# LoRA-merged attention block followed by a magnitude-masked gated feed-forward layer

A Trainium2 kernel in raw Bass, and a series of changes to it. Each change is traced through the code, then its result is given.

A prologue merges the LoRA terms into four weight matrices, splits each into high and low float32r parts, and prepares batch 0. `per_batch` then runs `body` over four batches: TensorE forms scores and projections in PSUM, ScalarE takes exponentials and high parts, VectorE takes maxima, low parts and layer-norm statistics, and GpSimd sums probabilities. The residual rows of batches 0 to 2 are stored to `x2_dram` and later reloaded into `y`, while the last batch's rows stay in place in `x_res`. `per_block` then runs the gated feed-forward over four slices of its width, adding each down product into `y`. Every engine has its own instruction stream, buffers share fixed SBUF offsets, and hand-counted semaphores such as `pj_ready` and `pj_done` order producers and consumers.

## The inputs

The reference program's inputs, by name, type and shape:

~~~text
L0_attn_x: float32 [4, 512, 512]
L0_attn_Wq: float32 [512, 512]
L0_attn_bq: float32 [512]
L0_attn_Bq: float32 [16, 512]
L0_attn_Aq: float32 [512, 16]
L0_attn_Wk: float32 [512, 512]
L0_attn_bk: float32 [512]
L0_attn_Bk: float32 [16, 512]
L0_attn_Ak: float32 [512, 16]
L0_attn_Wv: float32 [512, 512]
L0_attn_bv: float32 [512]
L0_attn_Bv: float32 [16, 512]
L0_attn_Av: float32 [512, 16]
L0_attn_Wo: float32 [512, 512]
L0_attn_bo: float32 [512]
L0_attn_Bo: float32 [16, 512]
L0_attn_Ao: float32 [512, 16]
L0_ffn_w_gate: float32 [512, 2048]
L0_ffn_w_up: float32 [512, 2048]
L0_ffn_w_down: float32 [2048, 512]
~~~

## The kernel

This version passes the check below. Parts that the changes do not touch are left out, as marked.

~~~python
from contextlib import ExitStack
import concourse.bass as bass
import concourse.mybir as mybir
P = 128
F32 = mybir.dt.float32
F32R = mybir.dt.float32r
BF16 = mybir.dt.bfloat16
ALU = mybir.AluOpType
ACT = mybir.ActivationFunctionType
AX = mybir.AxisListType
BATCHES, L, D = 4, 512, 512
HEADS, HD, RANK = 16, 32, 16
FF = 2048
KT = D // P
TT = L // P
KK = L // P
GH = P // HD
GROUPS = HEADS // GH
NT = BATCHES * TT
J = 4
SB = FF // (J * P)
LORA = 8.0 / RANK
SCALE = HD ** -0.5
EPS = 1e-5
STACK = 3 * HD
UNITS = KK * GH
LAST = BATCHES - 1
PJ_LN, PJ_V, PJ_O = TT, TT, TT
AT_LN = 0
AT_Q0 = AT_LN + PJ_LN
AT_V = AT_Q0 + 2
AT_Q1 = AT_V + PJ_V
AT_Q = (AT_Q0, AT_Q1, AT_Q1 + 2)
PJ_START = AT_Q1 + 4
PJ_BODY = 2 * GROUPS + PJ_LN + PJ_V + PJ_O
STACK_DMAS = 16 * 3 * GH
M_AFTER = [0] + [1] * 14 + [2]
LN_AFTER = {12: 2, 13: 3}
STATS_AFTER, NORMALISE_AFTER = ((8, 9, 10), (4, 5, 6)), (14, 10)
def pj_use(what, slot=0):
    if what in ("q", "k"):
        return (0, 6, 8, 10)[slot] + (what == "k")
    return {"ln": 2, "v": 12, "o": 16}[what]
def block_kernel(nc, x, wqkvo, lora_b, lora_a, bias_cols, bo_rows, w_gu, w_down, out):
    x2_dram = nc.dram_tensor("x2_dram", [NT, P, D], F32, kind="Internal").ap()
    x2_flat = x2_dram.rearrange("t p d -> (t p d)")
    x_rows = x.rearrange("p t d -> p (t d)")
    w_gu_rows = w_gu.rearrange("p s j a n -> p (s j a n)")
    w_down_rows = w_down.rearrange("p s j d -> p (s j d)")
    start = -(-nc.sbuf_base // 64) * 64
    with ExitStack() as ctx:
        def sb(name, at_kb, shape, dt=F32):
            return nc.alloc_sbuf_tensor_at(name, [P] + shape, dt, offset=start + int(at_kb * 1024))
        def sem(name):
            return ctx.enter_context(nc.semaphore(name))
        w_hi = [sb(f"w_hi_{n}", 16 * i, [KT, D], F32R) for i, n in enumerate("qkvo")]
        w_lo = [sb(f"w_lo_{n}", 16 * i + 8, [KT, D], F32R) for i, n in enumerate("qkvo")]
        w_raw = [sb(f"w_raw_{n}", 16 * i + 8, [KT, D]) for i, n in enumerate("qkvo")]
        xnT_hi = sb("xnT_hi", 64, [KT, L], F32R)
        xnT_lo = sb("xnT_lo", 72, [KT, L], F32R)
        qk_parts = sb("qk_parts", 80, [4, L], F32R)
        Q_HI, Q_LO, K_LO, K_HI = range(4)
        qk_parts1 = sb("qk_parts1", 128, [4, L], F32R)
        x_in = sb("x_in", 88, [2, D])
        y = sb("y", 64, [NT, D])
        x_res = y[:, LAST * TT:, :]
        probs = sb("probs", 96, [2, GH, L])
        oT_hi = sb("oT_hi", 96, [GROUPS, L], F32R)
        oT_lo = sb("oT_lo", 104, [GROUPS, L], F32R)
        x_first = sb("x_first", 96, [TT, D])
        p_sum = sb("p_sum", 112, [GH, L])
        v_sb = sb("v_sb", 120, [KK, D])
        o_raw = sb("o_raw", 128, [GROUPS, L])
        recip = sb("recip", 136, [L])
        bo_sb = sb("bo_sb", 138, [D])
        stacks = [sb(f"stack{g}", 140 + 16 * g, [2, GH, L], F32R) for g in range(GROUPS)]
        lora_stack = sb("lora_stack", 172, [2, 4, D], F32R)
        lora_raw = sb("lora_raw", 188, [2, 4, D])
        ident = sb("ident", 204, [P])
        row_max = sb("row_max", 204.5, [P], F32R)
        stats = sb("stats", 205, [4, 6])
        mv = sb("mv", 205.25, [TT, 2])
        rstd = sb("rstd", 205.5, [TT])
        neg_half = sb("neg_half", 205.75, [TT])
        var_eps = sb("var_eps", 206, [TT])
        neg_max = sb("neg_max", 206.25, [2, UNITS])
        bias = sb("bias", 206.5, [3, KT])
        ones = sb("ones", 206.75, [HD])
        gu_hi = sb("gu_hi", 0, [J, 2, KT * P], F32R)
        gu_lo = sb("gu_lo", 16, [J, 2, KT * P], F32R)
        gu_raw = sb("gu_raw", 16, [J, 2, KT * P])
        dn_hi = sb("dn_hi", 32, [J, D], F32R)
        dn_lo = sb("dn_lo", 40, [J, D], F32R)
        dn_raw = sb("dn_raw", 40, [J, D])
        h = sb("h", 48, [J, L])
        h_abs = sb("h_abs", 56, [J, L])
        hT_hi = sb("hT_hi", 96, [J, L], F32R)
        hT_lo = sb("hT_lo", 104, [J, L], F32R)
        silu = sb("silu", 112, [2, L])
        pair_max = sb("pair_max", 116, [2, L])
        pair_min = sb("pair_min", 120, [2, L])
        first_wins = sb("first_wins", 124, [2, L], BF16)
        both_01 = sb("both_01", 126, [L], BF16)
        both_23 = sb("both_23", 127, [L], BF16)
        tilt = sb("tilt", 130, [L], BF16)
        wins_up = sb("wins_up", 126, [2, L], BF16)
        wins_down = sb("wins_down", 128, [2, L], BF16)
        xn2 = sb("xn2", 132, [TT, D])
        xn2T_hi = sb("xn2T_hi", 140, [KT, NT * P], F32R)
        xn2T_lo = sb("xn2T_lo", 172, [KT, NT * P], F32R)
        banks = [ctx.enter_context(nc.psum_tensor(f"bank{i}", [P, 512], F32)) for i in range(8)]
        ps_s, ps_m, ps_pj, ps_o, ps_sum = banks[0:2], banks[2:4], banks[4:6], banks[6], banks[7]
# ... lines 113 to 120 left out
        lora_hi, lora_lo = sem("lora_hi"), [sem(f"lora_lo{half}") for half in range(2)]
        stats_step, var_ready, rstd_ready = sem("stats_step"), sem("var_ready"), sem("rstd_ready")
        w_hi_done, w_lo_done = [[sem(f"w_{part}_done_{n}") for n in "qkvo"] for part in ("hi", "lo")]
        x_in_loaded = [sem(f"x_in_loaded{i}") for i in range(2)]
        xn_ready = sem("xn_ready")
        pj_ready, pj_done = sem("pj_ready"), sem("pj_done")
        xnT_hi_done, qk_hi_done = sem("xnT_hi_done"), sem("qk_hi_done")
        stack_loaded = [sem(f"stack_loaded{g}") for g in range(GROUPS)]
        row_loaded = sem("row_loaded")
        m_ready, m_done = sem("m_ready"), sem("m_done")
        maxT_ready, maxT_done = sem("maxT_ready"), sem("maxT_done")
        s_ready, exp_done = sem("s_ready"), sem("exp_done")
        pv_done, psum_added = sem("pv_done"), sem("psum_added")
        sum_ready, recip_done, o_raw_done = sem("sum_ready"), sem("recip_done"), sem("o_raw_done")
        oT_hi_done, oT_lo_done = sem("oT_hi_done"), sem("oT_lo_done")
        x_res_loaded = sem("x_res_loaded")
        x_res_ready = sem("x_res_ready")
        x2_stored = [sem(f"x2_stored{i}") for i in range(2)]
        gu_loaded = [sem(f"gu_loaded{j}") for j in range(J)]
        dn_loaded = sem("dn_loaded")
        ffw_hi, ffw_lo = sem("ffw_hi"), sem("ffw_lo")
        x2_back = [sem(f"x2_back{c}") for c in range(LAST)]
        stats2_step, var2_ready, rstd2_ready = sem("stats2_step"), sem("var2_ready"), sem("rstd2_ready")
        xn2_ready, xn2T_ready = sem("xn2_ready"), sem("xn2T_ready")
        xn2T_hi_done, xn2T_done = sem("xn2T_hi_done"), sem("xn2T_done")
        gate_ready, up_ready = sem("gate_ready"), sem("up_ready")
        silu_done, h_ready, abs_done = sem("silu_done"), sem("h_ready"), sem("abs_done")
        mask_step, h_kept = sem("mask_step"), sem("h_kept")
        hT_hi_done, hT_lo_done = sem("hT_hi_done"), sem("hT_lo_done")
        down_ready, y_done = sem("down_ready"), sem("y_done")
        out_stored = sem("out_stored")
        def per_batch(body, eng, loop):
            body(0, True, False)
            with loop(1, LAST) as b:
                body(b, False, False)
            body(LAST, False, True)
        def per_block(step, loop):
            step(0, True, False)
            with loop(1, SB - 1) as s:
                step(s, False, False)
            step(SB - 1, False, True)
        def split_lora_lo(eng, ops, half):
            for side, copy in enumerate((2, 1)):
                eng.wait_ge(lora_hi, 2 * half + side + 1)
                if half and side:
                    eng.wait_ge(lora_lo[1], 1)
                rows, ms = slice(copy * HD, (copy + 1) * HD), slice(2 * half, 2 * half + 2)
                ops.tensor_tensor(lora_stack[rows, side, ms], lora_raw[rows, side, ms],
                                  lora_stack[rows, side, ms].bitcast(F32), ALU.subtract).then_inc(lora_lo[half], 1)
        def next_group(slot, b):
            return (slot + 1, b) if slot < GROUPS - 1 else (0, b + 1)
        def pj(b, what, slot=0, t=0):
            n = pj_use(what, slot)
            if isinstance(b, int) and b == LAST and what == "o":
                n = 2
            return PJ_START + PJ_BODY * b + n + t, (n + t) % 2
        block = ctx.enter_context(nc.Block())
        @block.sync
        def _(sp):
# ... lines 180 to 189 left out
            sp.dma_start(bo_sb[:], bo_rows).then_inc(bo_loaded, 16)
            def held(value):
                return value if isinstance(value, int) else sp.snap(value)
            def stack(g, split, parts=qk_parts):
                sp.wait_ge(pj_done, split)
                for j in range(GH):
                    for row, (of_q, of_k) in enumerate(((Q_HI, K_HI), (Q_HI, K_LO), (Q_LO, K_HI))):
                        sp.dma_start(stacks[g][row * HD:(row + 1) * HD, :, j, :].bitcast(F32),
                                     parts[j * HD:(j + 1) * HD, of_q:of_k + 1:of_k - of_q, :].bitcast(F32))\
                          .then_inc(stack_loaded[g], 16)
            def load_x_in(b, t, transposed):
                at = held(((b + 1) * TT + t) * D)
                sp.wait_ge(pj_ready, transposed)
                sp.dma_start(x_in[:, t % 2, :], x_rows[:, bass.ds(at, D)]).then_inc(x_in_loaded[t % 2], 16)
            for g in range(3):
                if g == 1:
                    for t in range(2):
                        load_x_in(0, t, AT_LN + TT)
                stack(g, AT_Q[g] + 2, qk_parts1 if g == 1 else qk_parts)
            def body(b, first, last):
                for slot in range(GROUPS):
                    if not last and slot == 0:
                        if not first:
                            sp.wait_ge(x2_stored[0], held(16 * b))
                        for t in range(2 if first else 0, TT):
                            load_x_in(b, t, held(pj(b, "ln", 0, t - 2)[0] + 1) if t >= 2 else
                                      held(pj(b - 1, "ln", 0, t + 2)[0] + 1))
                    if slot == (0 if last else 3):
                        transposed = held(pj(b - last, "ln", 0, TT - 1)[0] + 1)
                        at, stored = held(b * TT * D), held(16 * b)
                        sp.wait_ge(pj_ready, transposed)
                        if not first:
                            for i in range(2):
                                sp.wait_ge(x2_stored[i], stored)
                        sp.dma_start(x_res.rearrange("p t d -> p (t d)"), x_rows[:, bass.ds(at, TT * D)]).then_inc(x_res_loaded, 16)
                    if slot == 0 or not last:
                        stack((slot + 3) % GROUPS, held(pj(b, "k", slot)[0] + 1))
                    if last and slot == 1:
                        sp.wait_ge(pj_ready, pj(b, "k", 0)[0] + 1)
                        for j in range(J):
                            sp.dma_start(gu_raw[:, j], w_gu[:, 0, j]).then_inc(gu_loaded[j], 16)
                        sp.dma_start(dn_raw[:], w_down[:, 0]).then_inc(dn_loaded, 16)
                        sp.wait_ge(stack_loaded[3], STACK_DMAS * BATCHES)
                        for c in range(BATCHES - 1):
                            sp.dma_start(y[:, c * TT:(c + 1) * TT, :],
                                         x2_dram[c * TT:(c + 1) * TT].rearrange("t p d -> p t d")).then_inc(x2_back[c], 16)
                if not last:
                    for i in range(2):
                        computed, at = held(pj(b, "o", 0, 2 * i + 1)[0] + 1), held((b * TT + 2 * i) * P * D)
                        sp.wait_ge(pj_done, computed)
                        sp.dma_start(x2_flat[bass.ds(at, 2 * P * D)].rearrange("(t p d) -> p t d", t=2, p=P),
                                     x_res[:, 2 * i:2 * i + 2, :]).then_inc(x2_stored[i], 16)
            per_batch(body, sp, sp.Fori)
            def block_step(s, first, last):
                if not first:
                    done, at = held(16 * s), held(s * J * D)
                    sp.wait_ge(down_ready, done)
                    sp.dma_start(dn_raw[:].rearrange("p j d -> p (j d)"), w_down_rows[:, bass.ds(at, J * D)]).then_inc(dn_loaded, 16)
                if not last:
                    for j in range(J):
                        done, at = held(16 * s + 12 + j + 1), held(((s + 1) * J + j) * 2 * KT * P)
                        sp.wait_ge(up_ready, done)
                        sp.dma_start(gu_raw[:, j].rearrange("p a n -> p (a n)"), w_gu_rows[:, bass.ds(at, 2 * KT * P)]).then_inc(gu_loaded[j], 16)
            per_block(block_step, sp.Fori)
            for c in range(BATCHES):
                sp.wait_ge(y_done, NT * (SB - 1) + TT * (c + 1))
                sp.dma_start(out[:, c * TT:(c + 1) * TT, :], y[:, c * TT:(c + 1) * TT, :]).then_inc(out_stored, 16)
            sp.wait_ge(out_stored, 16 * BATCHES)
        @block.tensor
        def _(pe):
            def three(dst, a_hi, a_lo, b_hi, b_lo, first, last):
                nc.tensor.matmul(dst, a_hi, b_hi, start=first, stop=False)
                nc.tensor.matmul(dst, a_hi, b_lo, start=False, stop=False)
                return nc.tensor.matmul(dst, a_lo, b_hi, start=False, stop=last)
            def pj_free(use):
                if not isinstance(use, int) or use >= 2:
                    pe.wait_ge(pj_done, use - 1)
            def project_q(m, g, use, bank, tiles=range(KT)):
                if 0 in tiles:
                    pj_free(use)
                for c in tiles:
                    last = three(ps_pj[bank][:], w_hi[m][:, c, g * P:(g + 1) * P], w_lo[m][:, c, g * P:(g + 1) * P],
                                 xnT_hi[:, c, :], xnT_lo[:, c, :], c == 0, c == KT - 1)
                if KT - 1 in tiles:
                    last.then_inc(pj_ready, 1)
            def project_v(t, use, bank):
                pj_free(use)
                for c in range(KT):
                    last = three(ps_pj[bank][:], xnT_hi[:, c, t * P:(t + 1) * P], xnT_lo[:, c, t * P:(t + 1) * P],
                                 w_hi[2][:, c, :], w_lo[2][:, c, :], c == 0, c == KT - 1)
                last.then_inc(pj_ready, 1)
            def transpose_x(t, use, bank):
                pj_free(use)
                for c in range(KT):
                    last = nc.tensor.transpose(ps_pj[bank][:, c * P:(c + 1) * P], x_in[:, t % 2, c * P:(c + 1) * P], ident[:])
                last.then_inc(pj_ready, 1)
            def maxima_tile(g, u, n):
                j, t = u // TT, u % TT
                if not isinstance(n, int) or n >= 2:
                    pe.wait_ge(m_done, n - 1)
                nc.tensor.matmul(ps_m[u % 2][:], stacks[g][0:STACK, 0, j, t * P:(t + 1) * P], stacks[g][0:STACK, 1, j, :],
                                 start=True, stop=True).then_inc(m_ready, 1)
            def transpose_max(group):
                pe.wait_ge(m_done, UNITS * (group + 1))
                if not isinstance(group, int) or group >= 2:
                    pe.wait_ge(recip_done, group - 1)
                nc.tensor.transpose(ps_sum[0:UNITS, 0:P], neg_max_of(group), ident[:]).then_inc(maxT_ready, 1)
            def neg_max_of(group):
                return neg_max[:, GPAR[0], :]
            GPAR = [0]
            def lora(uses):
                for n in uses:
                    m, c = n // KT, n % KT
                    if n >= len(ps_lora):
                        pe.wait_ge(lora_done, n - len(ps_lora) + 1)
                    pe.wait_ge(lora_lo[m // 2], 2)
                    nc.tensor.matmul(ps_lora[n % len(ps_lora)][:], lora_stack[0:STACK, 0, m, c * P:(c + 1) * P],
                                     lora_stack[0:STACK, 1, m, :],
                                     start=True, stop=True).then_inc(lora_ready, 1)
# ... lines 309 to 335 left out
            def body(b, first, last):
# ... lines 337 to 394 left out
                for t in range(TT):
# ... lines 396 to 400 left out
                    last_mm.then_inc(pj_ready, 1)
            def weigh(b, slot, group, kt):
                pe.wait_ge(exp_done, UNITS * group + GH * (kt + 1))
                if kt == 0:
                    if not isinstance(group, int) or group >= 1:
# ... lines 406 to 415 left out
            def transpose_xn2(c):
                for t in range(TT):
                    if c == 0 and t == 0:
                        pe.wait_ge(pj_done, pj(LAST, "o", 0, TT - 1)[0] + 1)
                    if c >= 3:
                        pe.wait_ge(y_done, TT * (c - 3) + t + 1)
                    pe.wait_ge(xn2_ready, TT * c + t + 1)
                    for k in range(KT):
                        mm = nc.tensor.transpose(ps_y[t][:, k * P:(k + 1) * P], xn2[:, t, k * P:(k + 1) * P], ident[:])
                    mm.then_inc(xn2T_ready, 1)
            def down(q, s, c):
                if c == 0:
                    pe.wait_ge(ffw_lo, 5 * s + 5)
                pe.wait_ge(hT_lo_done, q + 1)
                pe.wait_ge(hT_hi_done, q + 1)
                for t in range(TT):
                    if not isinstance(q, int) or q >= 1:
                        pe.wait_ge(y_done, TT * (q - 1) + t + 1)
                    for j in range(J):
                        mm = three(ps_y[t][:], hT_hi[:, j, t * P:(t + 1) * P], hT_lo[:, j, t * P:(t + 1) * P],
                                   dn_hi[:, j, :], dn_lo[:, j, :], j == 0, j == J - 1)
                    mm.then_inc(down_ready, 1)
            transpose_xn2(0)
            def block_step(s, first, last):
                for c in range(BATCHES):
# ... lines 441 to 457 left out
                    if first and c >= 1:
                        pe.wait_ge(xn2T_done, min(TT * (c + 2), NT))
                    if c:
                        down(q - 1, s, c - 1)
                    elif not first:
                        down(q - 1, s - 1, BATCHES - 1)
            per_block(block_step, pe.Fori)
            down(NT - 1, SB - 1, BATCHES - 1)
        @block.gpsimd
        def _(pool):
# ... lines 468 to 473 left out
            nc.gpsimd.affine_select(out=ident[:], in_=ident[:], compare_op=ALU.not_equal, fill=1.0, base=0,
                                    pattern=[[-1, P]], channel_multiplier=1).then_inc(consts_ready, 1)
            def inverse_deviation(n, at):
                pool.wait_ge(var_ready, n + 1)
                nc.gpsimd.tensor_tensor(rstd[:, at], var_eps[:, at], neg_half[:, at], ALU.pow).then_inc(rstd_ready, 1)
            def weight_lo(m):
                for c in range(KT):
                    pool.wait_ge(w_hi_done[m], c + 1)
                    nc.gpsimd.tensor_tensor(w_lo[m][:, c], w_raw[m][:, c], w_hi[m][:, c].bitcast(F32), ALU.subtract)\
                      .then_inc(w_lo_done[m], 1)
            for g in range(GROUPS):
                pool.wait_ge(consts_ready, 3 + g)
                nc.gpsimd.memset(stacks[g][STACK:STACK + 1, 1, :, :].bitcast(F32), 1.0).then_inc(consts_ready, 1)
            pool.wait_ge(consts_ready, 3 + GROUPS)
            inverse_deviation(0, slice(0, TT))
            pool.wait_ge(rstd_ready, 1)
            split_lora_lo(pool, nc.gpsimd, 1)
            pool.wait_ge(lora_lo[1], 2)
            weight_lo(0)
            weight_lo(2)
            weight_lo(3)
            def body(b, first, last):
                for slot in range(GROUPS):
                    group = GROUPS * b + slot
                    for kt in range(1, KK - 1):
                        if slot < 2 and not last and kt == 2:
                            inverse_deviation(2 * b + slot + 1, slice(2 * slot, 2 * slot + 2))
                        for j in range(GH):
                            pool.wait_ge(exp_done, UNITS * group + GH * kt + j + 1)
                            if kt == 1:
                                if not isinstance(group, int) or group >= 1:
                                    pool.wait_ge(sum_ready, group)
                                a = probs[:, 0, j, :]
                            else:
                                pool.wait_ge(psum_added, 2 * GH * group + GH * (kt - 2) + j + 1)
                                a = p_sum[:, j, :]
                            nc.gpsimd.tensor_tensor(p_sum[:, j, :], a, probs[:, kt % 2, j, :], ALU.add).then_inc(psum_added, 1)
                if first:
                    pool.wait_ge(bo_loaded, 16)
                pool.wait_ge(x_res_loaded, 16 * (b + 1))
                for t in range(TT):
                    nc.gpsimd.tensor_tensor(x_res[:, t, :], x_res[:, t, :], bo_sb[:], ALU.add).then_inc(x_res_ready, 1)
            per_batch(body, pool, pool.Fori)
            def split_gu(s, j):
                pool.wait_ge(ffw_hi, 5 * s + j + 1)
                nc.gpsimd.tensor_tensor(gu_lo[:, j], gu_raw[:, j], gu_hi[:, j].bitcast(F32), ALU.subtract).then_inc(ffw_lo, 1)
            def split_dn(s):
                pool.wait_ge(ffw_hi, 5 * s + 5)
                nc.gpsimd.tensor_tensor(dn_lo[:], dn_raw[:], dn_hi[:].bitcast(F32), ALU.subtract).then_inc(ffw_lo, 1)
            def pow2(c):
                pool.wait_ge(var2_ready, c + 1)
                nc.gpsimd.tensor_tensor(rstd[:, 0:TT], var_eps[:, 0:TT], neg_half[:, 0:TT], ALU.pow).then_inc(rstd2_ready, 1)
            for j in range(J):
                split_gu(0, j)
            pow2(0)
            split_dn(0)
            for c in range(1, BATCHES):
                pow2(c)
            def block_step(s, first, last):
                if not first:
                    split_dn(s)
                if not last:
                    for j in range(J):
                        split_gu(s + 1, j)
            per_block(block_step, pool.Fori)
        @block.scalar
        def _(act):
            def hi_of(dst, src, bias_col=None):
                if bias_col is None:
                    return nc.scalar.activation(dst, src, ACT.Copy)
                return nc.scalar.activation(dst, src, ACT.Identity, bias=bias_col)
            def xnT_part(t, use, bank):
                act.wait_ge(pj_ready, use + 1)
                hi_of(xnT_hi[:, :, t * P:(t + 1) * P],
                      ps_pj[bank][:].rearrange("p (c n) -> p c n", c=KT)).then_inc(xnT_hi_done, 1)
            def qk_part(m, g, use, bank, parts=qk_parts):
                act.wait_ge(pj_ready, use + 1)
                hi_of(parts[:, (Q_HI, K_HI)[m], :], ps_pj[bank][:], bias[:, m, g:g + 1]).then_inc(qk_hi_done, 1)
            def max_row(slot, group):
                act.wait_ge(maxT_ready, group + 1)
                if not isinstance(group, int) or group >= 1:
                    act.wait_ge(row_loaded, 16 * group)
                hi_of(row_max[0:UNITS, :], ps_sum[0:UNITS, 0:P]).then_inc(maxT_done, 1)
                act.wait_ge(maxT_done, group + 1)
                act.dma_start(stacks[slot][STACK:STACK + 1, 0, :, :].bitcast(F32), row_max[0:UNITS, :].bitcast(F32))\
                   .then_inc(row_loaded, 16)
            def weight_hi(m):
                for c in range(KT):
                    act.wait_ge(lora_done, KT * m + c + 1)
                    hi_of(w_hi[m][:, c], w_raw[m][:, c]).then_inc(w_hi_done[m], 1)
# ... lines 564 to 582 left out
            def body(b, first, last):
                for slot in range(GROUPS):
# ... lines 585 to 587 left out
                    for u in range(UNITS):
# ... lines 589 to 591 left out
                        if not (first and slot == 0 and kt < 2):
                            if j == 0:
                                act.wait_ge(pv_done, KK * group + kt - 1)
                            if kt == 1:
                                if j == 0:
                                    act.wait_ge(sum_ready, group)
                            else:
                                act.wait_ge(psum_added, 2 * GH * group + (j + 1 if kt else j + 1 - GH))
                        nc.scalar.activation(probs[:, kt % 2, j, :], ps_s[u % 2][:], ACT.Exp, scale=SCALE).then_inc(exp_done, 1)
                        if slot == 1 and not last and u in LN_AFTER:
                            xnT_part(LN_AFTER[u], *pj(b, "ln", 0, LN_AFTER[u]))
                    if maxima:
                        max_row(nslot, group + 1)
                    if slot == 0 or not last:
                        prev = (slot + 2) % GROUPS
                        act.wait_ge(stack_loaded[prev], STACK_DMAS * (b + (1 if slot < 2 else 2)))
                        qk_part(0, (slot + 3) % GROUPS, *pj(b, "q", slot))
                        qk_part(1, (slot + 3) % GROUPS, *pj(b, "k", slot))
# ... lines 610 to 617 left out
            def gu_hi_part(s, j):
                act.wait_ge(gu_loaded[j], 16 * (s + 1))
                hi_of(gu_hi[:, j], gu_raw[:, j]).then_inc(ffw_hi, 1)
            def dn_hi_part(s):
                act.wait_ge(dn_loaded, 16 * (s + 1))
                hi_of(dn_hi[:], dn_raw[:]).then_inc(ffw_hi, 1)
            def ffn_weights(s):
                for j in range(J):
                    gu_hi_part(s, j)
                dn_hi_part(s)
            per_batch(body, act, act.Fori)
            def xn2T_part(c):
                for t in range(TT):
                    act.wait_ge(xn2T_ready, TT * c + t + 1)
                    hi_of(xn2T_hi[:, :, c * L + t * P:c * L + (t + 1) * P],
                          ps_y[t][:].rearrange("p (c n) -> p c n", c=KT)).then_inc(xn2T_hi_done, 1)
# ... lines 634 to 637 left out
                    def gate(j):
                        n = J * q + j
                        act.wait_ge(gate_ready, n + 1)
                        if not first or n >= 2:
                            act.wait_ge(h_ready, n - 1)
                        nc.scalar.activation(silu[:, j % 2, :], ps_gate[j % 2][:], ACT.Silu).then_inc(silu_done, 1)
                    def size(j):
                        act.wait_ge(h_ready, J * q + j + 1)
                        if not first or c >= 1:
                            act.wait_ge(mask_step, 10 * (q - 1) + 3)
                        nc.scalar.activation(h_abs[:, j, :], h[:, j, :], ACT.Abs).then_inc(abs_done, 1)
# ... lines 649 to 672 left out
        def _(dve):
            def statistics(src, step, var_sem, loaded, count, tiles=range(TT), arrived=16):
                n = len(tiles)
                dve.wait_ge(loaded, arrived)
                for t in tiles:
                    nc.vector.bn_stats(stats[:, t, :], src(t)).then_inc(step, 1)
                for i, t in enumerate(tiles):
                    dve.wait_ge(step, count + i + 1)
                    nc.vector.bn_aggr(mv[:, t, :], stats[:, t, :]).then_inc(step, 1)
                dve.wait_ge(step, count + 2 * n)
                at = slice(tiles[0], tiles[0] + n)
                nc.vector.tensor_scalar(var_eps[:, at], mv[:, at, 1], EPS, None, ALU.add).then_inc(var_sem, 1)
            def normalise(dst, src, mean, r):
                return nc.vector.tensor_scalar(dst, src, mean, r, ALU.subtract, ALU.mult)
            def xnT_part(t, use, bank, n):
                dve.wait_ge(xnT_hi_done, n + 1)
                nc.vector.tensor_tensor(xnT_lo[:, :, t * P:(t + 1) * P],
                                        ps_pj[bank][:].rearrange("p (c n) -> p c n", c=KT),
                                        xnT_hi[:, :, t * P:(t + 1) * P].bitcast(F32), ALU.subtract).then_inc(pj_done, 1)
            def qk_part(m, g, bank, n, parts=qk_parts):
                dve.wait_ge(qk_hi_done, n + 1)
                nc.vector.scalar_tensor_tensor(parts[:, (Q_LO, K_LO)[m], :], ps_pj[bank][:], bias[:, m, g:g + 1],
                                               parts[:, (Q_HI, K_HI)[m], :].bitcast(F32), ALU.add, ALU.subtract).then_inc(pj_done, 1)
            def v_part(t, use, bank):
                dve.wait_ge(pj_ready, use + 1)
                nc.vector.tensor_copy(v_sb[:, t, :], ps_pj[bank][:]).then_inc(pj_done, 1)
            def reduce(u, n, par):
                dve.wait_ge(m_ready, n + 1)
                nc.vector.tensor_reduce(neg_max[:, par, u:u + 1], ps_m[u % 2][:], AX.X, ALU.max, negate=True).then_inc(m_done, 1)
            def lora_part(m):
                dve.wait_ge(w_loaded[m], 16)
                for c in range(KT):
                    n = KT * m + c
                    dve.wait_ge(lora_ready, n + 1)
                    nc.vector.scalar_tensor_tensor(w_raw[m][:, c, :], ps_lora[n % len(ps_lora)][:], LORA, w_raw[m][:, c, :],
                                                   ALU.mult, ALU.add).then_inc(lora_done, 1)
            nc.vector.memset(lora_raw[0:STACK, 0], 0.0).then_inc(lora_zeroed[0], 1)
            statistics(lambda t: x_first[:, t, :], stats_step, var_ready, x_first_loaded, 0)
# ... lines 711 to 713 left out
            for t in range(2):
                normalise(x_in[:, t, :], x_first[:, t, :], mv[:, t, 0:1], rstd[:, t:t + 1]).then_inc(xn_ready, 1)
            for t in range(TT):
                xnT_part(t, AT_LN + t, (AT_LN + t) % 2, t)
                if t < 2:
                    normalise(x_in[:, t, :], x_first[:, t + 2, :], mv[:, t + 2, 0:1], rstd[:, t + 2:t + 3]).then_inc(xn_ready, 1)
            lora_part(1)
            for c in range(KT):
# ... lines 722 to 733 left out
                if u == 9:
                    qk_part(0, 1, AT_Q[1] % 2, 2, qk_parts1)
            qk_part(1, 1, (AT_Q[1] + 1) % 2, 3, qk_parts1)
            qk_part(0, 2, AT_Q[2] % 2, 4)
            qk_part(1, 2, (AT_Q[2] + 1) % 2, 5)
            def body(b, first, last):
                for slot in range(GROUPS):
                    group = GROUPS * b + slot
                    maxima = not (last and slot == GROUPS - 1)
                    m_next = 0
                    for u in range(UNITS):
                        if slot == 1 and not last and u in LN_AFTER:
                            t = LN_AFTER[u]
                            ln_use, bank = pj(b, "ln", 0, t)
                            xnT_part(t, ln_use, bank, TT * (b + 1) + t)
                        if slot < 2 and not last and u - 1 in STATS_AFTER[slot][:2]:
                            dve.wait_ge(stats_step, 2 * TT * (b + 1) + TT * slot + 2 * (u - STATS_AFTER[slot][0]))
                        if maxima:
                            for _ in range(M_AFTER[u]):
                                reduce(m_next, UNITS * (group + 1) + m_next, (slot + 1) % 2)
                                m_next += 1
                        if slot < 2 and not last and u in STATS_AFTER[slot]:
                            next_statistics(b, slot, STATS_AFTER[slot].index(u))
                        if slot < 2 and not last and u == NORMALISE_AFTER[slot]:
                            next_normalise(b, slot)
                    dve.wait_ge(sum_ready, group + 1)
                    nc.vector.reciprocal(recip[:], ps_sum[:]).then_inc(recip_done, 1)
                    dve.wait_ge(recip_done, group + 1)
                    if slot == 0 and not first:
                        dve.wait_ge(oT_hi_done, GROUPS * b)
                    nc.vector.tensor_tensor(o_raw[:, slot, :], ps_o[:], recip[:], ALU.mult).then_inc(o_raw_done, 1)
                    if slot == 0 or not last:
                        for m, what in enumerate("qk"):
                            qk_part(m, (slot + 3) % GROUPS, pj(b, what, slot)[1], 6 + 8 * b + 2 * slot + m)
                    if slot == 0 and not last:
                        for t in range(2):
                            xnT_part(t, *pj(b, "ln", 0, t), TT * (b + 1) + t)
                for g in range(GROUPS):
                    if not last and g < 3:
                        v_part(g, *pj(b, "v", 0, g))
                    dve.wait_ge(oT_hi_done, GROUPS * b + g + 1)
                    nc.vector.scalar_tensor_tensor(oT_lo[:, g, :], o_raw[:, g, :], bias[:, 2, g:g + 1],
                                                   oT_hi[:, g, :].bitcast(F32), ALU.add, ALU.subtract).then_inc(oT_lo_done, 1)
                if not last:
                    v_part(3, *pj(b, "v", 0, 3))
                for t in range(TT):
                    o_use, bank = pj(b, "o", 0, t)
                    dve.wait_ge(pj_ready, o_use + 1)
                    dve.wait_ge(x_res_ready, TT * b + t + 1)
                    nc.vector.tensor_tensor(x_res[:, t, :], ps_pj[bank][:], x_res[:, t, :], ALU.add).then_inc(pj_done, 1)
            def next_statistics(b, pair, step):
                tiles = range(2 * pair, 2 * pair + 2)
                if step == 0:
                    for t in tiles:
                        dve.wait_ge(x_in_loaded[t % 2], 32 * b + 16 * (pair + 1))
                        nc.vector.bn_stats(stats[:, t, :], x_in[:, t % 2, :]).then_inc(stats_step, 1)
                elif step == 1:
                    for t in tiles:
                        nc.vector.bn_aggr(mv[:, t, :], stats[:, t, :]).then_inc(stats_step, 1)
                else:
                    nc.vector.tensor_scalar(var_eps[:, tiles[0]:tiles[0] + 2], mv[:, tiles[0]:tiles[0] + 2, 1], EPS, None,
                                            ALU.add).then_inc(var_ready, 1)
            def next_normalise(b, pair):
                dve.wait_ge(rstd_ready, 2 * b + pair + 2)
                for t in range(2 * pair, 2 * pair + 2):
                    normalise(x_in[:, t % 2, :], x_in[:, t % 2, :], mv[:, t, 0:1], rstd[:, t:t + 1]).then_inc(xn_ready, 1)
            per_batch(body, dve, dve.Fori)
            def norm2(c):
                statistics(lambda t: y[:, c * TT + t, :], stats2_step, var2_ready,
                           x2_back[c] if c < LAST else pj_done, 2 * TT * c,
                           arrived=16 if c < LAST else pj(LAST, "o", 0, TT - 1)[0] + 1)
                dve.wait_ge(rstd2_ready, c + 1)
                for t in range(TT):
                    if c:
                        dve.wait_ge(xn2T_ready, TT * (c - 1) + t + 1)
                    normalise(xn2[:, t, :], y[:, c * TT + t, :], mv[:, t, 0:1], rstd[:, t:t + 1]).then_inc(xn2_ready, 1)
            def xn2T_part(c):
                for t in range(TT):
                    dve.wait_ge(xn2T_hi_done, TT * c + t + 1)
                    at = slice(c * L + t * P, c * L + (t + 1) * P)
                    nc.vector.tensor_tensor(xn2T_lo[:, :, at], ps_y[t][:].rearrange("p (c n) -> p c n", c=KT),
                                            xn2T_hi[:, :, at].bitcast(F32), ALU.subtract).then_inc(xn2T_done, 1)
            norm2(0)
            xn2T_part(0)
            def add_down(q, c):
                for t in range(TT):
                    dve.wait_ge(down_ready, TT * q + t + 1)
                    nc.vector.tensor_tensor(y[:, c * TT + t, :], ps_y[t][:], y[:, c * TT + t, :], ALU.add).then_inc(y_done, 1)
            def block_step(s, first, last):
                for c in range(BATCHES):
                    q = BATCHES * s + c
                    if first and c < BATCHES - 1:
                        norm2(c + 1)
                    for j in range(J):
# ... lines 828 to 840 left out
                    nc.vector.tensor_tensor(first_wins[:], h_abs[:, 0:J:2, :], h_abs[:, 1:J:2, :], ALU.is_ge).then_inc(mask_step, 1)
                    dve.wait_ge(mask_step, step + 2)
                    nc.vector.tensor_tensor(both_01[:], pair_min[:, 0, :], pair_max[:, 1, :], ALU.is_ge).then_inc(mask_step, 1)
                    nc.vector.tensor_tensor(both_23[:], pair_min[:, 1, :], pair_max[:, 0, :], ALU.is_gt).then_inc(mask_step, 1)
                    dve.wait_ge(mask_step, step + 5)
                    nc.vector.tensor_tensor(tilt[:], both_01[:], both_23[:], ALU.subtract).then_inc(mask_step, 1)
                    dve.wait_ge(mask_step, step + 6)
                    for i in range(2):
                        nc.vector.tensor_tensor(wins_up[:, i, :], first_wins[:, i, :], tilt[:], ALU.add).then_inc(mask_step, 1)
                        nc.vector.tensor_tensor(wins_down[:, i, :], first_wins[:, i, :], tilt[:], ALU.subtract).then_inc(mask_step, 1)
                    dve.wait_ge(mask_step, step + 10)
                    kept = ((wins_up, 0, ALU.is_ge, 1.0), (wins_down, 0, ALU.is_le, 0.0),
                            (wins_down, 1, ALU.is_ge, 1.0), (wins_up, 1, ALU.is_le, 0.0))
# ... lines 854 to 863 left out
def kernel(**inputs):
# ... lines 865 to 882 left out
    args = [nc.dram_tensor(k, v.shape, mybir.dt.from_np(v.dtype), kind="ExternalInput").ap() for k, v in arrays.items()]
    out = nc.dram_tensor("x_out", (P, NT, D), F32, kind="ExternalOutput").ap()
# ... lines 885 to 889 left out
~~~

## The check

Each version is built for the chip and then run in the instruction-level simulator with its race detector on. The run must end, and the outputs must be finite and agree with the reference within bounds. A version can fail by a data race (a PSUM bank conflict among them), a semaphore race, a deadlock, NaN or inf, wrong values, a read of memory that it has not written, or a refusal by the build. The simulator fills memory that was never written with NaN and refuses most reads of bytes that still belong to an earlier tile.

## Change 1, to the kernel above

This one passes the check and is taken as given; some later changes start from it.

~~~diff
--- before.py
+++ after.py
@@ -35,8 +35,8 @@
 PJ_BODY = 2 * GROUPS + PJ_LN + PJ_V + PJ_O
 STACK_DMAS = 16 * 3 * GH
 M_AFTER = [0] + [1] * 14 + [2]
-LN_AFTER = {12: 2, 13: 3}
-STATS_AFTER, NORMALISE_AFTER = ((8, 9, 10), (4, 5, 6)), (14, 10)
+LN_AFTER = {9: 2, 11: 3}
+STATS_AFTER, NORMALISE_AFTER = (8, 5), (14, 8)
 def pj_use(what, slot=0):
     if what in ("q", "k"):
         return (0, 6, 8, 10)[slot] + (what == "k")
@@ -221,7 +221,7 @@
                         if not first:
                             for i in range(2):
                                 sp.wait_ge(x2_stored[i], stored)
-                        sp.dma_start(x_res.rearrange("p t d -> p (t d)"), x_rows[:, bass.ds(at, TT * D)]).then_inc(x_res_loaded, 16)
+                        sp.dma_start(x_res[:].rearrange("p t d -> p (t d)"), x_rows[:, bass.ds(at, TT * D)]).then_inc(x_res_loaded, 16)
                     if slot == 0 or not last:
                         stack((slot + 3) % GROUPS, held(pj(b, "k", slot)[0] + 1))
                     if last and slot == 1:
@@ -496,7 +496,7 @@
                 for slot in range(GROUPS):
                     group = GROUPS * b + slot
                     for kt in range(1, KK - 1):
-                        if slot < 2 and not last and kt == 2:
+                        if slot < 2 and not last and kt == 2 - slot:
                             inverse_deviation(2 * b + slot + 1, slice(2 * slot, 2 * slot + 2))
                         for j in range(GH):
                             pool.wait_ge(exp_done, UNITS * group + GH * kt + j + 1)
@@ -746,16 +746,14 @@
                             t = LN_AFTER[u]
                             ln_use, bank = pj(b, "ln", 0, t)
                             xnT_part(t, ln_use, bank, TT * (b + 1) + t)
-                        if slot < 2 and not last and u - 1 in STATS_AFTER[slot][:2]:
-                            dve.wait_ge(stats_step, 2 * TT * (b + 1) + TT * slot + 2 * (u - STATS_AFTER[slot][0]))
+                        if slot < 2 and not last and u == STATS_AFTER[slot]:
+                            next_statistics(b, slot)
+                        if slot < 2 and not last and u == NORMALISE_AFTER[slot]:
+                            next_normalise(b, slot)
                         if maxima:
                             for _ in range(M_AFTER[u]):
                                 reduce(m_next, UNITS * (group + 1) + m_next, (slot + 1) % 2)
                                 m_next += 1
-                        if slot < 2 and not last and u in STATS_AFTER[slot]:
-                            next_statistics(b, slot, STATS_AFTER[slot].index(u))
-                        if slot < 2 and not last and u == NORMALISE_AFTER[slot]:
-                            next_normalise(b, slot)
                     dve.wait_ge(sum_ready, group + 1)
                     nc.vector.reciprocal(recip[:], ps_sum[:]).then_inc(recip_done, 1)
                     dve.wait_ge(recip_done, group + 1)
@@ -781,18 +779,10 @@
                     dve.wait_ge(pj_ready, o_use + 1)
                     dve.wait_ge(x_res_ready, TT * b + t + 1)
                     nc.vector.tensor_tensor(x_res[:, t, :], ps_pj[bank][:], x_res[:, t, :], ALU.add).then_inc(pj_done, 1)
-            def next_statistics(b, pair, step):
-                tiles = range(2 * pair, 2 * pair + 2)
-                if step == 0:
-                    for t in tiles:
-                        dve.wait_ge(x_in_loaded[t % 2], 32 * b + 16 * (pair + 1))
-                        nc.vector.bn_stats(stats[:, t, :], x_in[:, t % 2, :]).then_inc(stats_step, 1)
-                elif step == 1:
-                    for t in tiles:
-                        nc.vector.bn_aggr(mv[:, t, :], stats[:, t, :]).then_inc(stats_step, 1)
-                else:
-                    nc.vector.tensor_scalar(var_eps[:, tiles[0]:tiles[0] + 2], mv[:, tiles[0]:tiles[0] + 2, 1], EPS, None,
-                                            ALU.add).then_inc(var_ready, 1)
+            def next_statistics(b, pair):
+                dve.wait_ge(x_in_loaded[1], 32 * b + 16 * (pair + 1))
+                statistics(lambda t: x_in[:, t % 2, :], stats_step, var_ready, x_in_loaded[0], 2 * TT * (b + 1) + TT * pair,
+                           range(2 * pair, 2 * pair + 2), 32 * b + 16 * (pair + 1))
             def next_normalise(b, pair):
                 dve.wait_ge(rstd_ready, 2 * b + pair + 2)
                 for t in range(2 * pair, 2 * pair + 2):
~~~

## Change 2, on top of change 1

~~~diff
--- before.py
+++ after.py
@@ -94,6 +94,7 @@
         dn_raw = sb("dn_raw", 40, [J, D])
         h = sb("h", 48, [J, L])
         h_abs = sb("h_abs", 56, [J, L])
+        y = sb("y", 64, [NT, D])
         hT_hi = sb("hT_hi", 96, [J, L], F32R)
         hT_lo = sb("hT_lo", 104, [J, L], F32R)
         silu = sb("silu", 112, [2, L])
~~~

The change adds a second `sb("y", 64, [NT, D])` beside the feed-forward buffers, while `x_res` remains a slice of the first `y`. Two things are to be checked: whether the build accepts a second tensor named `y` at the same offset, and whether `norm2` and `add_down`, reading the last `TT` rows through the new `y`, may read bytes written through `x_res`.

`alloc_sbuf_tensor_at` takes an explicit offset, and the kernel already puts `w_lo_q` and `w_raw_q` both at 8 KB, so a shared address is not refused at allocation. The string is a label that no printed line looks up. After the second call the Python name `y` means the new tensor, while `x_res = y[:, LAST * TT:, :]` stays a slice of the first.

A row of `y` is 2 KB, so `x_res` is rows 12 to 15, at 88 to 96 KB. In the last batch VectorE writes them with `nc.vector.tensor_tensor(x_res[:, t, :], ...)`. SP fills only rows 0 to 11 through the new `y`, on `x2_back`, and `norm2(0)` to `norm2(2)` read those. `norm2(3)` waits for `pj_done` at 14 + 60 + 2 + 3 + 1 = 80, the last `x_res` add, and its `bn_stats` reads row 12 through the new `y`.

Those bytes still belong to the first tensor, so the simulator refuses the read. On the chip both tensors are one address and the wait orders the data; only the simulator's ownership rule is broken.

Verdict: it reads memory that it has not written, or goes out of bounds.

Result: the version read memory that it had not written, or went out of bounds.

~~~text
RuntimeError: Attempt to read data for sbuf tensor y_100 (id: 57) accessed memory that's potentially conflicting with
  - y_66 (line 53, 
~~~

## Change 3, on top of change 1

~~~diff
--- before.py
+++ after.py
@@ -62,8 +62,7 @@
         Q_HI, Q_LO, K_LO, K_HI = range(4)
         qk_parts1 = sb("qk_parts1", 128, [4, L], F32R)
         x_in = sb("x_in", 88, [2, D])
-        y = sb("y", 64, [NT, D])
-        x_res = y[:, LAST * TT:, :]
+        x_res = sb("x_res", 88, [TT, D])
         probs = sb("probs", 96, [2, GH, L])
         oT_hi = sb("oT_hi", 96, [GROUPS, L], F32R)
         oT_lo = sb("oT_lo", 104, [GROUPS, L], F32R)
@@ -94,6 +93,7 @@
         dn_raw = sb("dn_raw", 40, [J, D])
         h = sb("h", 48, [J, L])
         h_abs = sb("h_abs", 56, [J, L])
+        y = sb("y", 64, [NT, D])
         hT_hi = sb("hT_hi", 96, [J, L], F32R)
         hT_lo = sb("hT_lo", 104, [J, L], F32R)
         silu = sb("silu", 112, [2, L])
~~~

The change makes `x_res` a tensor of its own at 88 KB and allocates `y` at 64 KB later, among the feed-forward buffers. Two things are to be checked: whether `x_res` covers exactly the bytes of the rows of `y` from `LAST * TT` on, and whether `norm2` and `add_down` may read through `y` the values that were last written through `x_res`.

The new `x_res` is `[TT, D]` in float32: 4 rows of 2 KB, from 88 to 96 KB. `y` is 16 such rows from 64 KB, so row `LAST * TT` = 12 starts at 64 + 24 = 88 KB and row 15 ends at 96 KB. The two cover the same bytes exactly, but they are now two separate tensors.

SP loads `x_res`, GpSimd adds `bo_sb` into it, and VectorE adds the output projection with `nc.vector.tensor_tensor(x_res[:, t, :], ps_pj[bank][:], x_res[:, t, :], ALU.add)`. For the last batch the store to `x2_flat` is skipped by `if not last:`, and the `x2_back` loads write `y` only for `c` in 0 to 2, rows 0 to 11. Nothing writes rows 12 to 15 through `y` before `norm2(3)`. That call waits for `pj_done` at 80, the last `x_res` add, and then `bn_stats` reads `y[:, 12, :]`.

The bytes at 88 KB still belong to `x_res`, so this read is refused. A chip would return the finished residual from that address; the order is sound and only the simulator's ownership rule is broken.

Verdict: it reads memory that it has not written, or goes out of bounds.

Result: the version read memory that it had not written, or went out of bounds.

~~~text
RuntimeError: Attempt to read data for sbuf tensor y_100 (id: 57) accessed memory that's potentially conflicting with
  - x_res_66 (line 53, 
~~~

## Change 4, to the kernel above

~~~diff
--- before.py
+++ after.py
@@ -139,7 +139,7 @@
         gu_loaded = [sem(f"gu_loaded{j}") for j in range(J)]
         dn_loaded = sem("dn_loaded")
         ffw_hi, ffw_lo = sem("ffw_hi"), sem("ffw_lo")
-        x2_back = [sem(f"x2_back{c}") for c in range(LAST)]
+        x2_back = [sem(f"x2_back{c}") for c in range(BATCHES)]
         stats2_step, var2_ready, rstd2_ready = sem("stats2_step"), sem("var2_ready"), sem("rstd2_ready")
         xn2_ready, xn2T_ready = sem("xn2_ready"), sem("xn2T_ready")
         xn2T_hi_done, xn2T_done = sem("xn2T_hi_done"), sem("xn2T_done")
@@ -202,7 +202,7 @@
                 sp.wait_ge(pj_ready, transposed)
                 sp.dma_start(x_in[:, t % 2, :], x_rows[:, bass.ds(at, D)]).then_inc(x_in_loaded[t % 2], 16)
             for g in range(3):
-                if g == 1:
+                if g == 2:
                     for t in range(2):
                         load_x_in(0, t, AT_LN + TT)
                 stack(g, AT_Q[g] + 2, qk_parts1 if g == 1 else qk_parts)
~~~

The change gives `x2_back` one more semaphore and moves the two early `load_x_in` calls from before the second prologue `stack` to before the third. Two things are to be checked: whether the second `stack`'s wait on `pj_done` can be met without those loads of `x_in`, and whether every signal and wait on `x2_back` still pairs up with the fourth semaphore present.

`stack(1, ...)` opens with `sp.wait_ge(pj_done, split)`, where `split` is `AT_Q[1] + 2` = 12, that is uses 0 to 11 of the projection banks. The prologue transposes, uses 0 to 3, read `x_in` as `normalise` fills it from `x_first`. Rows brought by `load_x_in(0, t, AT_LN + TT)` enter at `pj(0, "ln", 0, 0)`, use 14 + 2 = 16, and the printed waits on `x_in_loaded` stand in `next_statistics`, called from `body`. So the count of 12 needs nothing queued behind the wait on SP.

Each load still waits for `pj_ready` at 4. The Trainium skill's TensorE page says matmuls complete in program order, so all four transposes have finished reading `x_in`. The loads also still precede those of `t` 2 and 3 in `body`, which keeps the `x_in_loaded` counts.

SP raises `x2_back[c]` by 16 in `for c in range(BATCHES - 1)`, so for 0, 1 and 2. `norm2` waits on `x2_back[c] if c < LAST else pj_done`, so batch 3 uses `pj_done`. Index 3 is never raised and never awaited, and the other three pair one 16 with one wait for 16.

Verdict: it passes the check.

Result: the version passed the check.
